# First raw-semaphore version of a LoRA residual followed by paged grouped-query attention, with hi/lo float32r matmuls and a software-pipelined loop over 64 (KV head, batch) units

A Trainium2 kernel in raw Bass, reviewed for correctness before it was run.

## The reference

~~~python
import numpy as np
import jax
import jax.numpy as jnp
def _softmax(x, axis=-1):
    return jax.nn.softmax(x, axis=axis)
def _gelu(x):
    return jax.nn.gelu(x, approximate=True)
def _silu(x):
    return jax.nn.silu(x)
def _sigmoid(x):
    return jax.nn.sigmoid(x)
def _layernorm(x, axis=-1, eps=1e-05):
    m = jnp.mean(x, axis=axis, keepdims=True)
    v = jnp.var(x, axis=axis, keepdims=True)
    return (x - m) / jnp.sqrt(v + eps)
def _scatter_add(tgt, idx, src, axis=0):
    return tgt.at[idx].add(src)
def _segment_sum(src, seg, n):
    return jax.ops.segment_sum(src, seg, n)
kernel_name = 'mk_cond_resid_d2_seqx_r8_66e575'
def setup_inputs(seed: int=0):
    np.random.seed(seed)
    _w = jnp.asarray
    def _rec_inputs():
        import jax
        import jax.numpy as jnp
        _rk = jax.random.key(seed)
        x = -7.109e-05 + 0.9999 * jax.random.normal(jax.random.fold_in(_rk, 1), (8, 128, 512), jnp.float32)
        _lenS = 128 - jax.random.randint(jax.random.fold_in(_rk, 7), (8,), 0, max(1, 128 // 4) + 1, jnp.int32)
        _lenS2 = 128 - jax.random.randint(jax.random.fold_in(_rk, 8), (8,), 0, max(1, 128 // 4) + 1, jnp.int32)
        itok_B_0_15 = jax.random.randint(jax.random.fold_in(_rk, 11), (8,), 0, 16, jnp.int32)
        itok_Bx16_0_63 = jax.random.randint(jax.random.fold_in(_rk, 12), (8, 16), 0, 64, jnp.int32)
        itok_B_207_1644 = jax.random.randint(jax.random.fold_in(_rk, 13), (8,), 207, 1645, jnp.int32)
        return (x, itok_B_0_15, itok_Bx16_0_63, itok_B_207_1644)
    x, itok_B_0_15, itok_Bx16_0_63, itok_B_207_1644 = _rec_inputs()
    def _L0_cond_setup():
        import jax, jax.numpy as jnp
        import numpy as np
        MAX_LORAS = 16
        IN, OUT = (512, 512)
        B, S = (8, 256)
        key = jax.random.key(seed)
        k1, k2, k3 = jax.random.split(key, 3)
        x = jax.random.normal(k1, (B, S, IN), dtype=jnp.float32)
        adapter_ids = jax.random.randint(k2, (B,), 0, MAX_LORAS)
        weight = jax.random.normal(k3, (MAX_LORAS, OUT, IN), dtype=jnp.float32) * 0.02
        return {'x': x, 'adapter_ids': adapter_ids, 'weight': weight}
    _L0_cond_all = _L0_cond_setup()
    _L0_cond_in = {k: v for k, v in _L0_cond_all.items() if k in ('weight',)}
    del _L0_cond_all
    def _L1_cond_setup():
        import jax, jax.numpy as jnp
        import numpy as np
        B, S, HID = (4, 128, 512)
        D, HQ, HK = (128, 32, 8)
        PAGES, PSIZE, NPP = (64, 32, 16)
        THETA = 10000.0
        EPS = 1e-06
        SCALE = 1.0 / float(np.sqrt(D))
        def _rmsnorm(t, w):
            var = jnp.mean(t * t, axis=-1, keepdims=True)
            return t * jax.lax.rsqrt(var + EPS) * w
        def _rope(t, pos):
            inv_freq = 1.0 / THETA ** (jnp.arange(0, D, 2, dtype=jnp.float32) / D)
            freqs = pos[..., None].astype(jnp.float32) * inv_freq
            cos = jnp.cos(freqs)[:, :, None, :]
            sin = jnp.sin(freqs)[:, :, None, :]
            t1, t2 = (t[..., :D // 2], t[..., D // 2:])
            return jnp.concatenate([t1 * cos - t2 * sin, t2 * cos + t1 * sin], axis=-1)
        key = jax.random.key(seed)
        ks = jax.random.split(key, 10)
        x = jax.random.normal(ks[0], (B, S, HID), jnp.float32)
        Wq = jax.random.normal(ks[1], (HQ * D, HID), jnp.float32) * 0.02
        Wk = jax.random.normal(ks[2], (HK * D, HID), jnp.float32) * 0.02
        Wv = jax.random.normal(ks[3], (HK * D, HID), jnp.float32) * 0.02
        Wo = jax.random.normal(ks[4], (HID, HQ * D), jnp.float32) * 0.02
        q_norm_w = jax.random.uniform(ks[5], (D,), jnp.float32)
        k_norm_w = jax.random.uniform(ks[6], (D,), jnp.float32)
        k_cache = jax.random.normal(ks[7], (PAGES, PSIZE, HK, D), jnp.float32)
        v_cache = jax.random.normal(ks[8], (PAGES, PSIZE, HK, D), jnp.float32)
        block_table = jnp.arange(B * NPP, dtype=jnp.int32).reshape(B, NPP)
        cache_seqlens = jax.random.randint(ks[9], (B,), 0, 475).astype(jnp.int32)
        return dict(x=x, Wq=Wq, Wk=Wk, Wv=Wv, Wo=Wo, q_norm_w=q_norm_w, k_norm_w=k_norm_w, k_cache=k_cache, v_cache=v_cache, block_table=block_table, cache_seqlens=cache_seqlens)
    _L1_cond_all = _L1_cond_setup()
    _L1_cond_in = {k: v for k, v in _L1_cond_all.items() if k in ('Wq', 'Wk', 'Wv', 'Wo', 'q_norm_w', 'k_norm_w', 'k_cache', 'v_cache')}
    del _L1_cond_all
    return {'x': x, 'itok_B_0_15': itok_B_0_15, 'itok_Bx16_0_63': itok_Bx16_0_63, 'itok_B_207_1644': itok_B_207_1644, 'L0_cond_weight': _L0_cond_in['weight'], 'L1_cond_Wq': _L1_cond_in['Wq'], 'L1_cond_Wk': _L1_cond_in['Wk'], 'L1_cond_Wv': _L1_cond_in['Wv'], 'L1_cond_Wo': _L1_cond_in['Wo'], 'L1_cond_q_norm_w': _L1_cond_in['q_norm_w'], 'L1_cond_k_norm_w': _L1_cond_in['k_norm_w'], 'L1_cond_k_cache': _L1_cond_in['k_cache'], 'L1_cond_v_cache': _L1_cond_in['v_cache']}
def reference(x, itok_B_0_15, itok_Bx16_0_63, itok_B_207_1644, L0_cond_weight, L1_cond_Wq, L1_cond_Wk, L1_cond_Wv, L1_cond_Wo, L1_cond_q_norm_w, L1_cond_k_norm_w, L1_cond_k_cache, L1_cond_v_cache):
    import jax
    import jax.numpy as jnp
    def _L0_cond_ref(x, adapter_ids, weight):
        import jax, jax.numpy as jnp
        import numpy as np
        MAX_LORAS = 16
        IN, OUT = (512, 512)
        B, S = (8, 256)
        w = weight[adapter_ids]
        return jnp.einsum('bsi,boi->bso', x, w)
    def _L1_cond_ref(x, Wq, Wk, Wv, Wo, q_norm_w, k_norm_w, k_cache, v_cache, block_table, cache_seqlens):
        import jax, jax.numpy as jnp
        import numpy as np
        B, S, HID = (4, 128, 512)
        D, HQ, HK = (128, 32, 8)
        PAGES, PSIZE, NPP = (64, 32, 16)
        THETA = 10000.0
        EPS = 1e-06
        SCALE = 1.0 / float(np.sqrt(D))
        def _rmsnorm(t, w):
            var = jnp.mean(t * t, axis=-1, keepdims=True)
            return t * jax.lax.rsqrt(var + EPS) * w
        def _rope(t, pos):
            inv_freq = 1.0 / THETA ** (jnp.arange(0, D, 2, dtype=jnp.float32) / D)
            freqs = pos[..., None].astype(jnp.float32) * inv_freq
            cos = jnp.cos(freqs)[:, :, None, :]
            sin = jnp.sin(freqs)[:, :, None, :]
            t1, t2 = (t[..., :D // 2], t[..., D // 2:])
            return jnp.concatenate([t1 * cos - t2 * sin, t2 * cos + t1 * sin], axis=-1)
        bsz, seqlen, _ = x.shape
        q = jnp.einsum('bsd,ed->bse', x, Wq).reshape(bsz, seqlen, HQ, D)
        k = jnp.einsum('bsd,ed->bse', x, Wk).reshape(bsz, seqlen, HK, D)
        v = jnp.einsum('bsd,ed->bse', x, Wv).reshape(bsz, seqlen, HK, D)
        q = _rmsnorm(q, q_norm_w)
        k = _rmsnorm(k, k_norm_w)
        pos = cache_seqlens[:, None] + jnp.arange(seqlen)[None, :]
        q = _rope(q, pos)
        k = _rope(k, pos)
        L = NPP * PSIZE
        kc = k_cache[block_table].reshape(bsz, L, HK, D)
        vc = v_cache[block_table].reshape(bsz, L, HK, D)
        k_all = jnp.concatenate([kc, k], axis=1)
        v_all = jnp.concatenate([vc, v], axis=1)
        valid_c = jnp.arange(L)[None, :] < cache_seqlens[:, None]
        valid = jnp.concatenate([valid_c, jnp.ones((bsz, seqlen), dtype=bool)], axis=1)
        rep = HQ // HK
        k_all = jnp.repeat(k_all, rep, axis=2)
        v_all = jnp.repeat(v_all, rep, axis=2)
        scores = jnp.einsum('bqhd,bkhd->bhqk', q, k_all) * SCALE
        scores = jnp.where(valid[:, None, None, :], scores, -1e+30)
        probs = jax.nn.softmax(scores, axis=-1)
        o = jnp.einsum('bhqk,bkhd->bqhd', probs, v_all)
        o = o.reshape(bsz, seqlen, HQ * D)
        return jnp.einsum('bse,de->bsd', o, Wo)
    x = x + _L0_cond_ref(x, itok_B_0_15, L0_cond_weight)
    x = x + _L1_cond_ref(x, L1_cond_Wq, L1_cond_Wk, L1_cond_Wv, L1_cond_Wo, L1_cond_q_norm_w, L1_cond_k_norm_w, L1_cond_k_cache, L1_cond_v_cache, itok_Bx16_0_63, itok_B_207_1644)
    return x
_drawn_inputs = setup_inputs
def setup_inputs(seed=0):
    import zlib
    import numpy as np
    out = dict(_drawn_inputs(seed))
    spreads = {}
    factors = {'L1_cond_Wk': 8.0,
     'L1_cond_Wv': 35.381,
     'L1_cond_q_norm_w': 3.166,
     'L1_cond_k_norm_w': 22.24,
     'L1_cond_k_cache': 8.0,
     'L1_cond_v_cache': 8.0}
    for name, (base, spread) in spreads.items():
        noise = np.random.default_rng([zlib.crc32(name.encode()), seed]).standard_normal(out[name].shape)
        drawn = base * np.exp(spread * noise) if base else spread * noise
        out[name] = jnp.asarray(drawn.astype(out[name].dtype))
    for name, factor in factors.items():
        out[name] = (out[name] * factor).astype(out[name].dtype)
    return out
~~~

## The kernel

A first version; none has passed the check yet.

The kernel computes both residual layers in one launch. A gathered per-batch weight matmul updates `acc`. Eight KV heads by eight batches then run projection, RMS norm, RoPE, masked softmax over 512 paged keys plus 128 new ones, and the output projection back into `acc`. Most large products are three float32r matmuls on hi/lo halves, to stay near fp32 accuracy. A small `Queue`/`Marks` layer turns named dependencies into semaphore values, so unit `u`'s attention overlaps unit `u+1`'s projections and the remaining LoRA batches.

~~~python
from contextlib import ExitStack
import numpy as np
import concourse.bass as bass
from concourse import mybir
F32 = mybir.dt.float32
F32R = mybir.dt.float32r
BF16 = mybir.dt.bfloat16
I32 = mybir.dt.int32
ALU = mybir.AluOpType
ACT = mybir.ActivationFunctionType
P = 128
NB = 8
NK = 8
G = 4
HID = 512
D = 128
NT = 4
KEYS = 640
NU = NB * NK
SCALE = 1.0 / float(np.sqrt(D))
EPS = 1e-6
WC = 1024
NWC = 5
MAGIC = 12582912.0
TWO_PI_1 = 6.28125
TWO_PI_2 = 0.0019350051879882812
TWO_PI_3 = 3.0199159819567027e-07
HALF_PI = 1.5707963267948966
PI_IN = 3.1415925
class Marks:
    def __init__(self):
        self.at = {}
        self.count = {}
    def put(self, name, sem, step):
        assert name not in self.at, name
        self.count[id(sem)] = self.count.get(id(sem), 0) + step
        if name is not None:
            self.at[name] = (sem, self.count[id(sem)])
    def step(self, sem, step):
        self.count[id(sem)] = self.count.get(id(sem), 0) + step
class Queue:
    def __init__(self, marks, sem):
        self.marks, self.sem, self.items = marks, sem, []
    def add(self, fn, name=None, after=()):
        if name is not None:
            self.marks.put(name, self.sem, 1)
        self.items.append((fn, [a for a in after if a is not None], self.sem if name else None, 1))
    def dma(self, fn, sem, name=None, after=()):
        if name is None:
            self.marks.step(sem, 16)
        else:
            self.marks.put(name, sem, 16)
        self.items.append((fn, [a for a in after if a is not None], sem, 16))
    def emit(self, eng):
        seen = {}
        for fn, after, sem, step in self.items:
            for a in after:
                s, v = self.marks.at[a]
                if seen.get(id(s), 0) < v:
                    eng.wait_ge(s, v)
                    seen[id(s)] = v
            ins = fn(eng)
            if sem is not None:
                ins.then_inc(sem, step)
def build(nc, x, xt, lw, wall, kv, ids, table, lens, qw, kw, inv, iota, rows, out):
    with ExitStack() as ctx:
        def sb(name, shape, dt=F32):
            return ctx.enter_context(nc.sbuf_tensor(name, shape, dt))
        def pb(name, shape, dt=F32):
            return ctx.enter_context(nc.psum_tensor(name, shape, dt))
        def sem(name):
            return ctx.enter_context(nc.semaphore(name))
        xh = sb("xh", [P, 4, NB * P], F32R)
        xl = sb("xl", [P, 4, NB * P], F32R)
        acc = sb("acc", [P, NB, HID])
        wh = sb("wh", [P, NWC * WC], F32R)
        wl = sb("wl", [P, NWC * WC], F32R)
        wraw = sb("wraw", [P, 2, WC])
        xts = sb("xts", [P, 2, 4, P])
        lws = sb("lws", [P, 4, HID])
        tab = sb("tab", [P, NB, 4, D])
        mask = sb("mask", [P, NB, KEYS], BF16)
        raw = sb("raw", [P, 2, NT, 2 * D])
        qkv = sb("qkv", [P, 768])
        m1 = sb("m1", [P, G, D])
        m2 = sb("m2", [P, G, D])
        k1 = sb("k1", [P, D])
        k2 = sb("k2", [P, D])
        sqd = sb("sqd", [P, D])
        qh = sb("qh", [P, G * P], F32R)
        ql = sb("ql", [P, G * P], F32R)
        kh = sb("kh", [P, KEYS], F32R)
        kl = sb("kl", [P, KEYS], F32R)
        vh = sb("vh", [P, 2, NT + 1, D], F32R)
        vl = sb("vl", [P, 2, NT + 1, D], F32R)
        pr = sb("pr", [P, G, KEYS])
        pth = sb("pth", [P, 3, G * P], F32R)
        ptl = sb("ptl", [P, 3, G * P], F32R)
        oh = sb("oh", [P, G * P], F32R)
        ol = sb("ol", [P, G * P], F32R)
        ident = sb("ident", [P, P])
        ssq = sb("ssq", [P, 2, 8])
        var = sb("var", [P, 2, 8])
        rst = sb("rst", [P, 2, 8])
        mhalf = sb("mhalf", [P, 8])
        mx = sb("mx", [P, 2, G])
        nb = sb("nb", [P, 2, G])
        sm = sb("sm", [P, 2, G])
        rc = sb("rc", [P, 2, G])
        lensb = sb("lensb", [P, NB], I32)
        idsb = sb("idsb", [P, NB], I32)
        tabb = sb("tabb", [P, NB * NT], I32)
        rowsb = sb("rowsb", [P, 4])
        lenf = sb("lenf", [P, NB])
        posf = sb("posf", [P, NB])
        idf = sb("idf", [P, NB])
        tabf = sb("tabf", [P, NB * NT])
        kidx = sb("kidx", [P, NK, NB * NT], I32)
        lidx = sb("lidx", [P, NB, 4], I32)
        inv_s = m1[:, 0, 0:64]
        qw_s = m1[:, 1, :]
        kw_s = m1[:, 2, :]
        ang = pr[:, 0, 0:512].rearrange("p (b f) -> p b f", b=NB)
        rnd = pr[:, 1, 0:512].rearrange("p (b f) -> p b f", b=NB)
        sn = pr[:, 2, 0:512].rearrange("p (b f) -> p b f", b=NB)
        cs = pr[:, 3, 0:512].rearrange("p (b f) -> p b f", b=NB)
        iot = qkv[:, 0:KEYS]
        S = pb("S", [P, 2, 2, 512])
        T = pb("T", [P, 2, 512])
        M = pb("M", [P, 2, 512])
        s_pe, s_act, s_dve, s_pool = sem("s_pe"), sem("s_act"), sem("s_dve"), sem("s_pool")
        d_small = sem("d_small")
        d_w = [sem("d_w0"), sem("d_w1")]
        d_x = [sem("d_x0"), sem("d_x1")]
        d_lw = sem("d_lw")
        d_raw = [sem("d_raw0"), sem("d_raw1")]
        d_out = sem("d_out")
        marks = Marks()
        PE, AC, DV, PO, SP = (Queue(marks, s) for s in (s_pe, s_act, s_dve, s_pool, None))
        def bc(src, n):
            return src.unsqueeze(0).broadcast_to([P, n])
        SP.dma(lambda e: e.dma_start(idsb[:, :], bc(ids, NB)), d_small)
        SP.dma(lambda e: e.dma_start(rowsb[:, :], rows), d_small)
        for g in range(4):
            SP.dma(lambda e, g=g: e.dma_start(
                tabb[32 * g:32 * g + 32, :],
                table[g:g + 1, :].broadcast_to([32, NB * NT])), d_small)
        SP.dma(lambda e: e.dma_start(lensb[:, :], bc(lens, NB)), d_small)
        SP.dma(lambda e: e.dma_start(inv_s, inv), d_small)
        SP.dma(lambda e: e.dma_start(qw_s, bc(qw, D)), d_small)
        SP.dma(lambda e: e.dma_start(kw_s, bc(kw, D)), d_small)
        SP.dma(lambda e: e.dma_start(iot, iota), d_small, "small")
        def load_x(b):
            after = (f"L0mm{b - 2}",) if b >= 2 else ()
            SP.dma(lambda e: e.dma_start(xts[:, b % 2, :, :], xt[b]), d_x[b % 2], after=after)
            SP.dma(lambda e: e.dma_start(acc[:, b, :], x[b]), d_x[b % 2], f"x{b}")
        def load_w(hk, c):
            i = NWC * hk + c
            after = (f"Whi{i - 2}", f"Wlo{i - 2}") if i >= 2 else ()
            SP.dma(lambda e: e.dma_start(wraw[:, i % 2, :], wall[hk, :, c * WC:(c + 1) * WC]),
                   d_w[i % 2], f"W{i}", after)
        PO.add(lambda e: e.memset(ident[:, :], 0.0), "id0")
        PO.add(lambda e: e.affine_select(out=ident[:, :], in_=ident[:, :], compare_op=ALU.not_equal,
                                         fill=1.0, base=0, pattern=[[-1, P]], channel_multiplier=1),
               "ident", ("id0",))
        PO.add(lambda e: e.memset(mhalf[:, :], -0.5), "mhalf")
        DV.add(lambda e: e.tensor_copy(idf[:, :], idsb[:, :]), "idf", ("small",))
        for t in range(4):
            DV.add(lambda e, t=t: e.tensor_scalar(lidx[:, :, t], idf[:, :], 512.0, rowsb[:, 2:3],
                                                  ALU.mult, ALU.add) if t == 0 else
                   e.tensor_scalar(lidx[:, :, t], lidx[:, :, 0], float(128 * t), None, ALU.add),
                   f"lidx{t}", ("idf",) if t == 0 else ("lidx0",))
        DV.add(lambda e: e.tensor_copy(tabf[:, :], tabb[:, :]), "tabf", ("small",))
        DV.add(lambda e: e.tensor_scalar(kidx[:, 0, :], tabf[:, :], 32.0, rowsb[:, 1:2],
                                         ALU.mult, ALU.add), "kidx0", ("tabf",))
        for h in range(1, NK):
            DV.add(lambda e, h=h: e.tensor_scalar(kidx[:, h, :], kidx[:, 0, :], float(2048 * h), None,
                                                  ALU.add), f"kidx{h}", ("kidx0",))
        DV.add(lambda e: e.tensor_copy(lenf[:, :], lensb[:, :]), "lenf", ("small",))
        DV.add(lambda e: e.tensor_scalar(posf[:, :], lenf[:, :], rowsb[:, 0:1], None, ALU.add),
               "posf", ("lenf",))
        for b in range(NB):
            DV.add(lambda e, b=b: e.tensor_scalar(ang[:, b, :], inv_s, posf[:, b:b + 1], None,
                                                  ALU.mult), f"ang{b}", ("posf", "small"))
        DV.add(lambda e: e.tensor_scalar(rnd, ang, float(1.0 / (2 * np.pi)), MAGIC, ALU.mult,
                                         ALU.add), "rnd0", (f"ang{NB - 1}",))
        DV.add(lambda e: e.tensor_scalar(rnd, rnd, -MAGIC, None, ALU.add), "rnd1", ("rnd0",))
        prev = "rnd1"
        for i, c in enumerate((TWO_PI_1, TWO_PI_2, TWO_PI_3)):
            DV.add(lambda e, c=c: e.scalar_tensor_tensor(out=ang, in0=rnd, scalar=-c, in1=ang,
                                                         op0=ALU.mult, op1=ALU.add),
                   f"red{i}", (prev,))
            prev = f"red{i}"
        DV.add(lambda e: e.tensor_scalar(ang, ang, PI_IN, -PI_IN, ALU.min, ALU.max), "red", (prev,))
        DV.add(lambda e: e.tensor_scalar(rnd, ang, -1.0, None, ALU.mult), "neg", ("red",))
        DV.add(lambda e: e.tensor_tensor(rnd, rnd, ang, ALU.max), "abs", ("neg",))
        DV.add(lambda e: e.tensor_scalar(rnd, rnd, -1.0, HALF_PI, ALU.mult, ALU.add), "carg", ("abs",))
        AC.add(lambda e: e.activation(sn, ang, ACT.Sin), "sin", ("red",))
        AC.add(lambda e: e.activation(cs, rnd, ACT.Sin), "cos", ("carg",))
        for b in range(NB):
            DV.add(lambda e, b=b: e.tensor_scalar(mask[:, b, :], iot, lenf[:, b:b + 1], -1e30,
                                                  ALU.is_ge, ALU.mult), f"mask{b}", ("lenf", "small"))
        def halves(ap):
            return ap.rearrange("p (a f) -> p a f", a=2)
        for n, (w, s) in enumerate(((qw_s, SCALE), (kw_s, 1.0))):
            for a in range(2):
                wv = w[:, 64 * a:64 * a + 64].unsqueeze(1).broadcast_to([P, NB, 64])
                DV.add(lambda e, n=n, a=a, wv=wv, s=s: e.scalar_tensor_tensor(
                    out=tab[:, :, 2 * n, 64 * a:64 * a + 64], in0=cs, scalar=s, in1=wv,
                    op0=ALU.mult, op1=ALU.mult), f"tabc{n}{a}", ("cos",))
                DV.add(lambda e, n=n, a=a, wv=wv, s=s: e.scalar_tensor_tensor(
                    out=tab[:, :, 2 * n + 1, 64 * a:64 * a + 64], in0=sn, scalar=-s if a else s,
                    in1=wv, op0=ALU.mult, op1=ALU.mult), f"tabs{n}{a}", ("sin",))
        def if_(cond, name):
            return name if cond else None
        def three(e, o, lh, ll, rh, rl, first, last):
            e.matmul(o, lh, rh, start=first, stop=False)
            e.matmul(o, lh, rl, start=False, stop=False)
            return e.matmul(o, ll, rh, start=False, stop=last)
        def split_w(hk, c, lo_on):
            i = NWC * hk + c
            free = {0: "projq", 1: "projq", 2: "projkv", 3: "y", 4: "y"}[c]
            last = if_(hk > 0, f"{free}{NB * hk - 1}")
            sl = slice(c * WC, (c + 1) * WC)
            AC.add(lambda e: e.activation(wh[:, sl], wraw[:, i % 2, :], ACT.Copy), f"Whi{i}",
                   (f"W{i}", last))
            lo_on.add(lambda e: e.tensor_tensor(wl[:, sl], wraw[:, i % 2, :],
                                                wh[:, sl].bitcast(F32), ALU.subtract),
                      f"Wlo{i}", (f"W{i}", f"Whi{i}", last))
        def gather_l0(b):
            for t in range(4):
                PO.dma(lambda e, t=t: e.indirect_dma_start(
                    out=lws[:, t, :], out_offset=None, in_=lw,
                    in_offset=bass.IndirectOffsetOnAxis(ap=lidx[:, b, t:t + 1], axis=0)),
                    d_lw, f"lw{b}" if t == 3 else None,
                    (f"lidx{t}", if_(b > 0, f"L0mm{b - 1}")))
        def l0_mm(b, free):
            def f(e):
                for t in range(4):
                    i = e.matmul(S[:, 0, 0, :], xts[:, b % 2, t, :], lws[:, t, :],
                                 start=(t == 0), stop=(t == 3))
                return i
            PE.add(f, f"L0mm{b}", (f"x{b}", f"lw{b}", free))
        def l0_add(b):
            DV.add(lambda e: e.tensor_tensor(acc[:, b, :], acc[:, b, :], S[:, 0, 0, :], ALU.add),
                   f"L0add{b}", (f"L0mm{b}", f"x{b}"))
        def l0_t(b, free):
            def f(e):
                for t in range(4):
                    i = e.transpose(S[:, 0, 1, t * P:(t + 1) * P], acc[:, b, t * P:(t + 1) * P],
                                    ident[:, :])
                return i
            PE.add(f, f"L0T{b}", (f"L0add{b}", "ident", free))
        def l0_hi(b):
            src = S[:, 0, 1, :].rearrange("p (t n) -> p t n", t=4)
            AC.add(lambda e: e.activation(xh[:, :, b * P:(b + 1) * P], src, ACT.Copy), f"xh{b}",
                   (f"L0T{b}",))
        def l0_lo(b):
            src = S[:, 0, 1, :].rearrange("p (t n) -> p t n", t=4)
            DV.add(lambda e: e.tensor_tensor(xl[:, :, b * P:(b + 1) * P], src,
                                             xh[:, :, b * P:(b + 1) * P].bitcast(F32), ALU.subtract),
                   f"xl{b}", (f"xh{b}", f"L0T{b}"))
        def gather_kv(v):
            hk, b = divmod(v, NB)
            for t in range(NT):
                PO.dma(lambda e, t=t: e.indirect_dma_start(
                    out=raw[:, v % 2, t, :], out_offset=None, in_=kv,
                    in_offset=bass.IndirectOffsetOnAxis(ap=kidx[:, hk, NT * b + t:NT * b + t + 1],
                                                        axis=0)),
                    d_raw[v % 2], f"raw{v}" if t == NT - 1 else None,
                    (f"kidx{hk}", if_(v >= 2, f"kcT{v - 2}"), if_(v >= 2, f"Vlo{v - 2}")))
        def pe_projq(v):
            hk, b = divmod(v, NB)
            def f(e):
                for t in range(4):
                    xs = slice(b * P, (b + 1) * P)
                    ws = slice(t * 512, (t + 1) * 512)
                    i = three(e, M[:, 0, :], xh[:, t, xs], xl[:, t, xs], wh[:, ws], wl[:, ws],
                              t == 0, t == 3)
                return i
            PE.add(f, f"projq{v}", (f"xl{b}", f"xh{b}", f"Whi{NWC * hk}", f"Whi{NWC * hk + 1}",
                                    f"Wlo{NWC * hk}", f"Wlo{NWC * hk + 1}", if_(v >= 2, f"ol{v - 2}")))
        def pe_projkv(v):
            hk, b = divmod(v, NB)
            def f(e):
                for t in range(4):
                    xs = slice(b * P, (b + 1) * P)
                    ws = slice(2048 + t * 256, 2048 + (t + 1) * 256)
                    i = three(e, M[:, 1, 0:256], xh[:, t, xs], xl[:, t, xs], wh[:, ws], wl[:, ws],
                              t == 0, t == 3)
                return i
            PE.add(f, f"projkv{v}", (f"Whi{NWC * hk + 2}", f"Wlo{NWC * hk + 2}",
                                     if_(v >= 1, f"ql{v - 1}")))
        def pe_kct(v):
            def f(e):
                for t in range(NT):
                    i = e.transpose(T[:, 0, t * P:(t + 1) * P], raw[:, v % 2, t, 0:D], ident[:, :])
                return i
            PE.add(f, f"kcT{v}", (f"raw{v}", "ident", if_(v >= 2, f"ptl{v - 2},4")))
        def pe_knt(v):
            PE.add(lambda e: e.transpose(T[:, 1, 0:P], k1[:, :], ident[:, :]), f"knT{v}",
                   (f"kadd{v}", if_(v >= 2, f"ptl{v - 2},3")))
        def pe_qt(v):
            def f(e):
                for r in range(G):
                    i = e.transpose(M[:, 1, r * P:(r + 1) * P], m1[:, r, :], ident[:, :])
                return i
            PE.add(f, f"qT{v}", (f"qadd{v}", f"copykv{v}"))
        def pe_s(u, g):
            s = g % 2
            def f(e):
                for a in range(2):
                    ks = slice(320 * a, 320 * a + 320)
                    qs = slice(g * P, (g + 1) * P)
                    i = three(e, S[:, s, a, 0:320], qh[:, qs], ql[:, qs], kh[:, ks], kl[:, ks],
                              True, True)
                return i
            prev = f"max{u},{g - 2}" if g >= 2 else if_(u >= 1, f"max{u - 1},{g + 2}")
            l0 = if_(g == 0 and u + 1 < NB, f"xl{u + 1}")
            PE.add(f, f"S{u},{g}", (f"qh{u}", f"ql{u}", f"kch{u}", f"kcl{u}", f"knh{u}", f"knl{u}",
                                    prev, l0))
        def pe_t(u, t):
            def f(e):
                for g in range(G):
                    i = e.transpose(T[:, t % 2, g * P:(g + 1) * P], pr[:, g, t * P:(t + 1) * P],
                                    ident[:, :])
                return i
            if t >= 2:
                free = f"ptl{u},{t - 2}"
            elif u + 1 < NU:
                free = f"kcl{u + 1}" if t == 0 else f"knl{u + 1}"
            else:
                free = f"ptl{u - 1},{4 if t == 0 else 3}"
            PE.add(f, f"T{u},{t}", (f"norm{u},3", free))
        def pe_pv(u, t):
            j = (5 * u + t) % 3
            PE.add(lambda e: three(e, M[:, 0, :], vh[:, u % 2, t, :], vl[:, u % 2, t, :],
                                   pth[:, j, :], ptl[:, j, :], t == 0, t == 4),
                   f"PV{u},{t}", (f"pth{u},{t}", f"ptl{u},{t}", f"Vlo{u}", f"vnl{u}",
                                  if_(u >= 1, f"yadd{u - 1}"), if_(u + 1 < NU, f"copyq{u + 1}")))
        def pe_y(u):
            hk = u // NB
            def f(e):
                for r in range(G):
                    ws = slice(3072 + r * 512, 3072 + (r + 1) * 512)
                    os_ = slice(r * P, (r + 1) * P)
                    i = three(e, M[:, 0, :], oh[:, os_], ol[:, os_], wh[:, ws], wl[:, ws],
                              r == 0, r == 3)
                return i
            PE.add(f, f"y{u}", (f"oh{u}", f"ol{u}", f"Whi{NWC * hk + 3}", f"Whi{NWC * hk + 4}",
                                f"Wlo{NWC * hk + 3}", f"Wlo{NWC * hk + 4}",
                                if_(u + 2 < NU, f"copyq{u + 2}")))
        def ac_copyq(v):
            AC.add(lambda e: e.activation(qkv[:, 0:512], M[:, 0, :], ACT.Copy), f"copyq{v}",
                   (f"projq{v}", if_(v >= 1, f"qm2{v - 1}"),
                    f"mask{NB - 1}" if v == 0 else None))
            for r in range(G):
                AC.add(lambda e, r=r: e.activation(sqd[:, :], qkv[:, r * D:(r + 1) * D], ACT.Square,
                                                   accum_out=ssq[:, v % 2, r:r + 1]),
                       f"sq{v},{r}", (f"copyq{v}",))
        def ac_copykv(v):
            AC.add(lambda e: e.activation(qkv[:, 512:768], M[:, 1, 0:256], ACT.Copy), f"copykv{v}",
                   (f"projkv{v}", if_(v >= 1, f"km2{v - 1}"), if_(v >= 1, f"vnl{v - 1}"),
                    f"mask{NB - 1}" if v == 0 else None))
            AC.add(lambda e: e.activation(sqd[:, :], qkv[:, 512:640], ACT.Square,
                                          accum_out=ssq[:, v % 2, 4:5]), f"sq{v},4", (f"copykv{v}",))
        def ac_exp(u, g):
            AC.add(lambda e: e.activation(pr[:, g, :], pr[:, g, :], ACT.Exp,
                                          bias=nb[:, u % 2, g:g + 1], scale=rst[:, u % 2, g:g + 1],
                                          accum_out=sm[:, u % 2, g:g + 1]),
                   f"exp{u},{g}", (f"nb{u},{g}", f"rst{u}"))
        def ac_kch(v):
            AC.add(lambda e: e.activation(kh[:, 0:512], T[:, 0, :], ACT.Copy), f"kch{v}",
                   (f"kcT{v}", if_(v >= 1, f"S{v - 1},3")))
        def ac_knh(v):
            AC.add(lambda e: e.activation(kh[:, 512:640], T[:, 1, 0:P], ACT.Copy), f"knh{v}",
                   (f"knT{v}",))
        def ac_qh(v):
            AC.add(lambda e: e.activation(qh[:, :], M[:, 1, :], ACT.Copy), f"qh{v}", (f"qT{v}",))
        def ac_pth(u, t):
            i = 5 * u + t
            j = i % 3
            w = f"PV{(i - 3) // 5},{(i - 3) % 5}" if i >= 3 else None
            AC.add(lambda e: e.activation(pth[:, j, :], T[:, t % 2, :], ACT.Copy), f"pth{u},{t}",
                   (f"T{u},{t}", w))
        def ac_oh(u):
            AC.add(lambda e: e.activation(oh[:, :], M[:, 0, :], ACT.Copy), f"oh{u}",
                   (f"PV{u},4",))
        def dv_max(u, g):
            b = u % NB
            DV.add(lambda e: e.tensor_tensor_reduce(
                pr[:, g, :].rearrange("p (a n) -> p a n", a=2), S[:, g % 2, :, 0:320],
                mask[:, b, :].rearrange("p (a n) -> p a n", a=2), 1.0, -3e38, ALU.add, ALU.max,
                mx[:, u % 2, g:g + 1]), f"max{u},{g}",
                (f"S{u},{g}", f"mask{b}", f"T{u - 1},4" if u else None))
            DV.add(lambda e: e.tensor_scalar(nb[:, u % 2, g:g + 1], mx[:, u % 2, g:g + 1],
                                             rst[:, u % 2, g:g + 1], -1.0, ALU.mult, ALU.mult),
                   f"nb{u},{g}", (f"max{u},{g}", f"rst{u}"))
        def dv_rcp(u, g):
            DV.add(lambda e: e.reciprocal(rc[:, u % 2, g:g + 1], sm[:, u % 2, g:g + 1]),
                   f"rcp{u},{g}", (f"exp{u},{g}",))
        def dv_ropeq(v):
            b = v % NB
            t = qkv[:, 0:512].rearrange("p (r d) -> p r d", r=G)
            c = tab[:, b, 0, :].unsqueeze(1).broadcast_to([P, G, D])
            s = tab[:, b, 1, :].unsqueeze(1).broadcast_to([P, G, D])
            DV.add(lambda e: e.tensor_tensor(m1[:, :, :], t, c, ALU.mult), f"qm1{v}",
                   (f"copyq{v}", if_(v >= 1, f"qT{v - 1}"), "tabc11", "tabs11"))
            DV.add(lambda e: e.tensor_tensor(m2[:, :, :], t, s, ALU.mult), f"qm2{v}",
                   (f"copyq{v}", if_(v >= 1, f"qadd{v - 1}")))
        def dv_ropek(v):
            b = v % NB
            t = qkv[:, 512:640]
            r = rst[:, v % 2, 4:5]
            DV.add(lambda e: e.scalar_tensor_tensor(out=k1[:, :], in0=t, scalar=r, in1=tab[:, b, 2, :],
                                                    op0=ALU.mult, op1=ALU.mult), f"km1{v}",
                   (f"copykv{v}", f"rst{v}", if_(v >= 1, f"knT{v - 1}"), "tabc11", "tabs11"))
            DV.add(lambda e: e.scalar_tensor_tensor(out=k2[:, :], in0=t, scalar=r, in1=tab[:, b, 3, :],
                                                    op0=ALU.mult, op1=ALU.mult), f"km2{v}",
                   (f"copykv{v}", f"rst{v}"))
            DV.add(lambda e: e.tensor_tensor(k1[:, 0:64], k1[:, 0:64], k2[:, 64:128], ALU.add),
                   None, (f"km2{v}",))
            DV.add(lambda e: e.tensor_tensor(k1[:, 64:128], k1[:, 64:128], k2[:, 0:64], ALU.add),
                   f"kadd{v}", (f"km2{v}",))
        def dv_kcl(v):
            DV.add(lambda e: e.tensor_tensor(kl[:, 0:512], T[:, 0, :], kh[:, 0:512].bitcast(F32),
                                             ALU.subtract), f"kcl{v}",
                   (f"kch{v}", if_(v >= 1, f"S{v - 1},3")))
        def dv_knl(v):
            DV.add(lambda e: e.tensor_tensor(kl[:, 512:640], T[:, 1, 0:P],
                                             kh[:, 512:640].bitcast(F32), ALU.subtract),
                   f"knl{v}", (f"knh{v}",))
        def dv_ql(v):
            DV.add(lambda e: e.tensor_tensor(ql[:, :], M[:, 1, :], qh[:, :].bitcast(F32),
                                             ALU.subtract), f"ql{v}", (f"qh{v}",))
        def dv_ptl(u, t):
            j = (5 * u + t) % 3
            DV.add(lambda e: e.tensor_tensor(ptl[:, j, :], T[:, t % 2, :], pth[:, j, :].bitcast(F32),
                                             ALU.subtract), f"ptl{u},{t}", (f"pth{u},{t}",))
        def dv_ol(u):
            DV.add(lambda e: e.tensor_tensor(ol[:, :], M[:, 0, :], oh[:, :].bitcast(F32),
                                             ALU.subtract), f"ol{u}", (f"oh{u}",))
        def dv_yadd(u):
            b = u % NB
            DV.add(lambda e: e.tensor_tensor(acc[:, b, :], acc[:, b, :], M[:, 0, :], ALU.add),
                   f"yadd{u}", (f"y{u}", if_(u < NB, f"L0T{b}")))
        def po_norm(u, g):
            PO.add(lambda e: e.tensor_scalar(pr[:, g, :], pr[:, g, :], rc[:, u % 2, g:g + 1], 1.0,
                                             ALU.mult, ALU.mult), f"norm{u},{g}", (f"rcp{u},{g}",))
        def po_vsplit(v):
            src = raw[:, v % 2, :, D:2 * D]
            war = if_(v >= 2, f"PV{v - 2},4")
            PO.add(lambda e: e.tensor_scalar(vh[:, v % 2, 0:NT, :], src, 1.0, 1.0, ALU.mult,
                                             ALU.mult), f"Vhi{v}", (f"raw{v}", war))
            PO.add(lambda e: e.tensor_tensor(vl[:, v % 2, 0:NT, :], src,
                                             vh[:, v % 2, 0:NT, :].bitcast(F32), ALU.subtract),
                   f"Vlo{v}", (f"Vhi{v}",))
        def po_vnew(v):
            src = qkv[:, 640:768]
            PO.add(lambda e: e.tensor_scalar(vh[:, v % 2, NT, :], src, 1.0, 1.0, ALU.mult,
                                             ALU.mult), f"vnh{v}",
                   (f"copykv{v}", if_(v >= 2, f"PV{v - 2},4")))
            PO.add(lambda e: e.tensor_tensor(vl[:, v % 2, NT, :], src,
                                             vh[:, v % 2, NT, :].bitcast(F32), ALU.subtract),
                   f"vnl{v}", (f"vnh{v}",))
        def po_qadd(v):
            PO.add(lambda e: e.tensor_tensor(m1[:, :, 0:64], m1[:, :, 0:64], m2[:, :, 64:128],
                                             ALU.add), None, (f"qm2{v}",))
            PO.add(lambda e: e.tensor_tensor(m1[:, :, 64:128], m1[:, :, 64:128], m2[:, :, 0:64],
                                             ALU.add), f"qadd{v}", (f"qm2{v}",))
        def po_rst(v):
            s = slice(0, 5)
            PO.add(lambda e: e.tensor_scalar(var[:, v % 2, s], ssq[:, v % 2, s], 1.0 / D, EPS,
                                             ALU.mult, ALU.add), f"var{v}", (f"sq{v},4",))
            PO.add(lambda e: e.tensor_tensor(rst[:, v % 2, s], var[:, v % 2, s], mhalf[:, s],
                                             ALU.pow), f"rst{v}", (f"var{v}", "mhalf"))
        load_x(0)
        load_w(0, 0)
        load_w(0, 1)
        load_x(1)
        gather_l0(0)
        gather_kv(0)
        l0_mm(0, None)
        l0_add(0)
        l0_t(0, None)
        l0_hi(0)
        l0_lo(0)
        gather_l0(1)
        split_w(0, 0, DV)
        split_w(0, 1, PO)
        load_w(0, 2)
        split_w(0, 2, DV)
        load_w(0, 3)
        load_w(0, 4)
        for u in range(-1, NU):
            v = u + 1
            real, nxt = u >= 0, v < NU
            lb = u + 2
            l0 = lb < NB
            hk, b = divmod(u, NB)
            if v + 1 < NU:
                gather_kv(v + 1)
            if real and b == NB - 2 and hk + 1 < NK:
                for c in range(2):
                    load_w(hk + 1, c)
            if real and b == NB - 1 and hk + 1 < NK:
                for c in range(2, 4):
                    load_w(hk + 1, c)
            if real and b == 0 and hk > 0:
                load_w(hk, 4)
            if u >= 1:
                ac_oh(u - 1)
            if real:
                pe_s(u, 0)
                pe_s(u, 1)
                dv_max(u, 0)
                ac_exp(u, 0)
            if u >= 1:
                dv_ol(u - 1)
            if real:
                dv_max(u, 1)
                ac_exp(u, 1)
                dv_rcp(u, 0)
                po_norm(u, 0)
                if b == NB - 1 and hk + 1 < NK:
                    split_w(hk + 1, 0, DV)
                    split_w(hk + 1, 1, DV)
            if nxt:
                pe_projq(v)
                ac_copyq(v)
                po_vsplit(v)
            if real:
                dv_rcp(u, 1)
                po_norm(u, 1)
            if nxt:
                dv_ropeq(v)
                po_qadd(v)
            if real:
                pe_s(u, 2)
                dv_max(u, 2)
                ac_exp(u, 2)
                if b == NB - 1 and hk + 1 < NK:
                    split_w(hk + 1, 2, PO)
            if nxt:
                pe_projkv(v)
                ac_copykv(v)
                po_rst(v)
            if real:
                dv_rcp(u, 2)
                po_norm(u, 2)
                pe_s(u, 3)
                dv_max(u, 3)
                ac_exp(u, 3)
            if nxt:
                pe_kct(v)
                dv_ropek(v)
            if real:
                dv_rcp(u, 3)
                po_norm(u, 3)
            if nxt:
                po_vnew(v)
                ac_kch(v)
                dv_kcl(v)
            if l0:
                l0_mm(lb, f"max{u},2" if real else "xl0")
                l0_add(lb)
                if lb + 1 < NB:
                    gather_l0(lb + 1)
                    load_x(lb + 1)
            if u >= 1:
                pe_y(u - 1)
                dv_yadd(u - 1)
                if u - 1 >= NU - NB:
                    bb = (u - 1) % NB
                    SP.dma(lambda e, bb=bb: e.dma_start(out[bb], acc[:, bb, :]), d_out, f"out{bb}",
                           (f"yadd{u - 1}",))
            if l0:
                l0_t(lb, None)
                l0_hi(lb)
                l0_lo(lb)
            if nxt:
                pe_knt(v)
                pe_qt(v)
                ac_knh(v)
                ac_qh(v)
                dv_knl(v)
                dv_ql(v)
            if real and b == 0:
                split_w(hk, 3, PO)
                split_w(hk, 4, PO)
            if real:
                pe_t(u, 0)
                pe_t(u, 1)
                for t in range(5):
                    pe_pv(u, t)
                    if t + 2 < 5:
                        pe_t(u, t + 2)
                    ac_pth(u, t)
                    dv_ptl(u, t)
        u = NU - 1
        ac_oh(u)
        dv_ol(u)
        pe_y(u)
        dv_yadd(u)
        bb = NB - 1
        SP.dma(lambda e: e.dma_start(out[bb], acc[:, bb, :]), d_out, f"out{bb}", (f"yadd{u}",))
        block = ctx.enter_context(nc.Block())
        @block.sync
        def _(e):
            SP.emit(e)
            e.wait_ge(d_out, 16 * NB)
        @block.gpsimd
        def _(e):
            PO.emit(e)
        @block.scalar
        def _(e):
            AC.emit(e)
        @block.vector
        def _(e):
            DV.emit(e)
        @block.tensor
        def _(e):
            PE.emit(e)
def kernel(x, itok_B_0_15, itok_Bx16_0_63, itok_B_207_1644, L0_cond_weight, L1_cond_Wq, L1_cond_Wk,
           L1_cond_Wv, L1_cond_Wo, L1_cond_q_norm_w, L1_cond_k_norm_w, L1_cond_k_cache,
           L1_cond_v_cache):
    import concourse.bacc as bacc
    from concourse.bass_utils import run_bass_kernel_spmd
    c = np.ascontiguousarray
    x = np.asarray(x)
    wq, wk, wv, wo = (np.asarray(w) for w in (L1_cond_Wq, L1_cond_Wk, L1_cond_Wv, L1_cond_Wo))
    def by_head(w, n):
        return w.reshape(NK, n, 4, P).transpose(0, 3, 2, 1)
    wq_h = by_head(wq, 512).reshape(NK, P, 2048)
    wkv_h = np.concatenate([by_head(wk, 128), by_head(wv, 128)], axis=3).reshape(NK, P, 1024)
    wo_h = wo.reshape(HID, NK, G, D).transpose(1, 3, 2, 0).reshape(NK, P, 2048)
    kc, vc = (np.asarray(a).transpose(2, 0, 1, 3) for a in (L1_cond_k_cache, L1_cond_v_cache))
    inv = (np.float32(1.0) / np.float32(10000.0) ** (np.arange(0, D, 2, dtype=np.float32) /
                                                    np.float32(D))).astype(np.float32)
    iota = np.where(np.arange(KEYS) < 512, np.arange(KEYS), -1.0e9).astype(np.float32)
    p = np.arange(P)
    rows = np.stack([p, p % 32, p, p], axis=1).astype(np.float32)
    arrays = {
        "x": c(x),
        "xt": c(x.reshape(NB, P, 4, P).transpose(0, 3, 2, 1)),
        "lw": c(np.asarray(L0_cond_weight).transpose(0, 2, 1).reshape(16 * HID, HID)),
        "wall": c(np.concatenate([wq_h, wkv_h, wo_h], axis=2)),
        "kv": c(np.stack([kc, vc], axis=3).reshape(NK * 2048, 2 * D)),
        "ids": c(np.asarray(itok_B_0_15)),
        "table": c(np.asarray(itok_Bx16_0_63).reshape(NB * NT, 4).transpose(1, 0)),
        "lens": c(np.asarray(itok_B_207_1644)),
        "qw": c(np.asarray(L1_cond_q_norm_w)),
        "kw": c(np.asarray(L1_cond_k_norm_w)),
        "inv": c(np.broadcast_to(inv, (P, 64))),
        "iota": c(np.broadcast_to(iota, (P, KEYS))),
        "rows": c(rows),
    }
    nc = bacc.Bacc("TRN2", target_bir_lowering=False, num_devices=1)
    ins = {}
    args = []
    for name, a in arrays.items():
        ins[f"in_{name}"] = a
        args.append(nc.dram_tensor(f"in_{name}", a.shape, mybir.dt.from_np(a.dtype),
                                   kind="ExternalInput").ap())
    o = nc.dram_tensor("out_0", (NB, P, HID), F32, kind="ExternalOutput").ap()
    build(nc, *args, o)
    r = run_bass_kernel_spmd(nc, [ins], core_ids=[0])
    return r.results[0]["out_0"]
~~~

## The check

The check is the build for the chip, then a run in the instruction-level simulator with its race detector on. The run must end, and the outputs must be finite and agree with the reference within bounds. The ways it can end:

A. it passes
B. a data race: two accesses to the same memory (SBUF, PSUM or DRAM) that nothing orders, a PSUM bank conflict among them
C. a semaphore race: a wait that different increments can meet, or an increment or clear that is not ordered with a wait and can change what the wait sees
D. deadlock or hang: instructions wait on each other for ever, whether the build finds the cycle, the simulator stops, or the run times out
E. NaN or inf turns up in an output or on the way
F. wrong values: finite, but they differ from the reference by more than the check allows
G. a read of memory that was never written or still holds another tile's data, or an access out of bounds
H. the build refuses the kernel: no space, an operand or instruction that the hardware rules do not allow, or a check of the builder such as low-precision accumulation
I. the chip stops the program with an error

## The review, before the run

**Space.** The SBUF tensors sum to about 202,640 bytes per partition (197.9 KiB). The Trainium skill page on SBUF gives about 208 KiB usable. S, T and M take 4+2+2 PSUM banks, which is exactly 8.

**Deadlock.** Almost every `after` names an item created earlier. There are three exceptions.
- `pe_pv(u,t)` and `pe_t(u,t+2)` precede `ac_pth`/`dv_ptl`, but these need only `T{u,t}` and the PV three steps back, which are already ahead on PE.
- `load_w(hk+1,2..3)` at `b == 7` waits on `Whi`/`Wlo` chunks split later in that iteration. Their inputs W were queued at `b == 6`, and nothing those splits need sits behind them on SP.

Every awaited name exists and none repeats.

**Semaphore counts.**
- `small` is the eleventh DMA on its semaphore, value 176, so it means all eleven.
- `d_x`, `d_w` and `d_raw` alternate by parity. The next user of a parity waits on consumers of the previous one (`L0mm{b-2}`, `Whi/Wlo{i-2}`, `kcT/Vlo{v-2}`).
- `d_lw` is gated by `L0mm{b-1}`.
- `d_out` is awaited only at its total, 128.

**PSUM.**
- M bank 0: `projq{v}` waits `ol{v-2}`, `y{u}` waits `copyq{u+2}`, and PV waits `yadd{u-1}` and `copyq{u+1}`. `projq1` has no explicit wait, but `S0,0` ahead of it waits `qh0`, which follows `copyq0`.
- M bank 1: `projkv` waits `ql{v-1}`, and `qT` waits `copykv`.
- T: `kcT`/`knT` wait `ptl{v-2},4` and `,3`; `T{u},0/1` wait `kcl`/`knl`; later ones wait `ptl{u},{t-2}`.
- S: each slot waits the matching `max`. `L0mm` waits `max{u},2`, and `S{u},0` waits `xl{u+1}`.
- ACT and DVE readers of one bank are chained: hi copy first, then the subtract that waits on it.

**SBUF reuse.**
- `pr` is rewritten only after `T{u-1},4`.
- `pth` has three slots and waits PV three steps back; `ptl` follows `pth`.
- `knh`, `knl`, `qh`, `ql` have no direct wait on old S reads, but `knT`/`qT` follow `S{v-1},3` on PE.
- `oh` waits `PV{u},4`, which follows `y{u-1}`.
- `rst{v}` follows `sq{v},4`, behind every `exp{v-2}` on ACT.
- Weight chunks wait for the previous head's last `projq`, `projkv` or `y`.
- Setup aliases hold: `copyq0` waits `mask7` before overwriting the iota, and `qm1` waits `tabc11`/`tabs11` before overwriting `qw`/`kw` in `m1`.

**Same-engine reads after writes.** The Vector page says program order alone does not make these safe. The code waits explicitly (`nb` on `max`, `rst` on `var`, `Vlo` on `Vhi`) or through a round trip (`yadd{u}` through `y{u}`, whose PV waited `yadd{u-1}`). Two spots rest on in-order completion: the unnamed first halves of `kadd`/`qadd`, and the discarded `sqd` written repeatedly by ACT. Nothing reads `sqd`.

**Layout.** `kidx` = page*32 + p%32 + 2048*head, at most 16383 of 16384 rows. `lidx` stays below 8192. Table rows map partition group g to page 4t+g. The column ranges of `wall` match projq, projkv and y. The RoPE signs work out through `-s if a else s`. GpSimd never touches PSUM, and no DVE op has two PSUM inputs.

**Uninitialised reads.** `max` reads only the 320 written columns per bank. `ssq` columns 0:5 are all written before `var`.

**Numerics.** The mask is -1e30 in bf16 and finite; the q rstd is positive and applied in the exp scale with a matching bias. At least 207 cached keys and all new keys are valid. Angles reach about 1771 rad, so n is about 282 and n*6.28125 is exact. The clamp keeps Sin inside ±pi. The dropped lo*lo term is tiny.

**Least trusted place.** The instruction forms: positional `tensor_tensor_reduce` with PSUM and bf16 inputs, `ALU.pow` on GpSimd, and GpSimd writing float32r. After that, the unsynchronised `sqd` rewrites. No line contradicts any of them.

Chances: A 0.64, B 0.10, C 0.02, D 0.03, E 0.02, F 0.06, G 0.02, H 0.10, I 0.01

Forecast: A

## The result

The version failed with a data race.

~~~text
RaceCondition: Single-core race (core 0)
WRITE(sqd) without proper synchronization with prior op WRITE(sqd) which is Activation instruction #8, but this WRITE is only synchronized with Activation instructions through #7.
Prior Instruction I-2718 : ACT Activation wait:S[s_act]>=7 out=[dt.float32@sqd_set:[[128, 128], [1, 128]], dt.float32@ssq_set:[[16, 128], [1, 1]]] in=[dt.float32@qkv_set:[[768, 128], [1, 128]], 0, 1, 0] func=ActivationFunctionType.Square  update:S[s_act]++1
Current Instruction I-2719 : ACT Activation out=[dt.float32@sqd_set:[[128, 128], [1, 128]], dt.float32@ssq_set+1:[[16, 128], [1, 1]]] in=[dt.float32@qkv_set+128:[[768, 128], [1, 128]], 0, 1, 0] func=ActivationFunctionType.Square  update:S[s_act]++1
~~~

## The repair

A later version passed the same check. Against the failing version:

~~~diff
--- before.py
+++ after.py
@@ -86,7 +86,7 @@
         m2 = sb("m2", [P, G, D])
         k1 = sb("k1", [P, D])
         k2 = sb("k2", [P, D])
-        sqd = sb("sqd", [P, D])
+        sqd = sb("sqd", [P, G + 1, D])
         qh = sb("qh", [P, G * P], F32R)
         ql = sb("ql", [P, G * P], F32R)
         kh = sb("kh", [P, KEYS], F32R)
@@ -355,14 +355,14 @@
                    (f"projq{v}", if_(v >= 1, f"qm2{v - 1}"),
                     f"mask{NB - 1}" if v == 0 else None))
             for r in range(G):
-                AC.add(lambda e, r=r: e.activation(sqd[:, :], qkv[:, r * D:(r + 1) * D], ACT.Square,
+                AC.add(lambda e, r=r: e.activation(sqd[:, r, :], qkv[:, r * D:(r + 1) * D], ACT.Square,
                                                    accum_out=ssq[:, v % 2, r:r + 1]),
                        f"sq{v},{r}", (f"copyq{v}",))
         def ac_copykv(v):
             AC.add(lambda e: e.activation(qkv[:, 512:768], M[:, 1, 0:256], ACT.Copy), f"copykv{v}",
                    (f"projkv{v}", if_(v >= 1, f"km2{v - 1}"), if_(v >= 1, f"vnl{v - 1}"),
                     f"mask{NB - 1}" if v == 0 else None))
-            AC.add(lambda e: e.activation(sqd[:, :], qkv[:, 512:640], ACT.Square,
+            AC.add(lambda e: e.activation(sqd[:, G, :], qkv[:, 512:640], ACT.Square,
                                           accum_out=ssq[:, v % 2, 4:5]), f"sq{v},4", (f"copykv{v}",))
         def ac_exp(u, g):
             AC.add(lambda e: e.activation(pr[:, g, :], pr[:, g, :], ACT.Exp,
~~~

## Which parts matter

Each of these was run through the same check:

- only the part of the repair at lines 89 to 89 (from `sqd = sb("sqd", [P, D])`) of the failing version: was refused by the build ("AssertionError: activation free size mismatch: AP[0] has 640 elements per partition, AP[1] has 128 elements per partition /   line 615, in build: @block.scalar /   line 617, in _: AC.emit(e)")
- only the part of the repair at lines 358 to 358 (from `AC.add(lambda e, r=r: e.activation(sqd[:, :], qkv[:, r * D:(r + 1) * D`) of the failing version: was refused by the build ("IndexError: too many indices for AP: access pattern is 2-dimensional, but 3 were indexed /   line 615, in build: @block.scalar /   line 617, in _: AC.emit(e)")
- only the part of the repair at lines 365 to 365 (from `AC.add(lambda e: e.activation(sqd[:, :], qkv[:, 512:640], ACT.Square,`) of the failing version: was refused by the build ("IndexError: too many indices for AP: access pattern is 2-dimensional, but 3 were indexed /   line 615, in build: @block.scalar /   line 617, in _: AC.emit(e)")
- the repair without its part at lines 89 to 89 (from `sqd = sb("sqd", [P, D])`) of the failing version: was refused by the build ("IndexError: too many indices for AP: access pattern is 2-dimensional, but 3 were indexed /   line 615, in build: @block.scalar /   line 617, in _: AC.emit(e)")
- the repair without its part at lines 358 to 358 (from `AC.add(lambda e, r=r: e.activation(sqd[:, :], qkv[:, r * D:(r + 1) * D`) of the failing version: was refused by the build ("AssertionError: activation free size mismatch: AP[0] has 640 elements per partition, AP[1] has 128 elements per partition /   line 615, in build: @block.scalar /   line 617, in _: AC.emit(e)")
- the repair without its part at lines 365 to 365 (from `AC.add(lambda e: e.activation(sqd[:, :], qkv[:, 512:640], ACT.Square,`) of the failing version: was refused by the build ("AssertionError: activation free size mismatch: AP[0] has 640 elements per partition, AP[1] has 128 elements per partition /   line 615, in build: @block.scalar /   line 617, in _: AC.emit(e)")

## Why

**The lines at fault.** `ac_copyq` queues four activations that all write one buffer:

`AC.add(lambda e, r=r: e.activation(sqd[:, :], qkv[:, r * D:(r + 1) * D], ACT.Square,`

Each has the same dependency list, `(f"copyq{v}",)`. No square names the one before it. `Queue.emit` issues a wait only under `if seen.get(id(s), 0) < v:`, so the first square waits for `copyq{v}` and the other three emit no wait at all.

**How the message comes about.** The named items of the ACT queue begin, in code order:

- `sin` 1, `cos` 2, `xh0` 3
- `Whi0` 4, `Whi1` 5, `Whi2` 6
- `copyq0` 7, `sq0,0` 8, `sq0,1` 9

The prior instruction carries `wait:S[s_act]>=7`, which is the wait on `copyq0`. It is Activation instruction #8, so it is `sq0,0`. The current instruction writes `ssq_set+1` and reads `qkv_set+128`, so it is `sq0,1`, and it has no wait field. ACT has therefore been synchronised with its own work only through #7, while #8 may still be writing the same 128 columns of `sqd`. The checker reports two unordered writes. The fact that both sit on one engine's queue does not count as order.

**How far the race reaches.** By reading, it lies among `sq{v},0` to `sq{v},3` in each unit. The fifth square was already ordered. For unit 0, `copykv0` is 12, and `sq0,4` waits for 12, which cannot be reached before squares 8 to 11 have finished. The first square of the next unit is also ordered: `exp{v},0` stands earlier on ACT and waits for `rst{v}`, which follows `var{v}`, which waits for `sq{v},4`. The tool stopped at the first pair, so the later pairs were not reported.

**The repair.** `sqd` becomes `[P, G + 1, D]`, and each square writes its own slot: `sqd[:, r, :]` for the queries and `sqd[:, G, :]` for the key. Squares of one unit then share no bytes. A slot is written again only in the next unit, behind the `exp`/`rst`/`var` chain above. This removes the conflict itself and does not merely hide it from the checker. No wait was added.

The partial runs do not rank the three edits. Each part alone, and the repair without any one part, was refused by the build, either for indexing a 2-dimensional tensor with three indices or for 640 elements against 128. They are one change. Giving the key square a slot of its own follows from the new shape; by the count above it had no race to cure. Reusing slot 0 there was not run.

A different cure would leave the buffer alone and add `sq{v},{r-1}` to the dependencies of each square with r > 0. That was not run.

**Other suspicions.** The repair touches nothing else and the later version passed. So the `tensor_tensor_reduce` form, the GpSimd `pow`, the unnamed `kadd`/`qadd` halves, the PSUM sharing and the numerics all stood up to this check.

## On a chip

Probably only the checker objects: in the code `sqd` appears only as an activation output and is never read, and the sums that are used go to separate columns of `ssq`, so whichever write to `sqd` lands last changes no result. The Trainium skill's VectorE page measures that program order fails to protect a same-engine read after a write, but nothing shown measures two ScalarE writes to the same SBUF bytes on silicon.

## The review in hindsight

The review found the spot and let it go. It wrote: "Two spots rest on in-order completion: the unnamed first halves of `kadd`/`qadd`, and the discarded `sqd` written repeatedly by ACT. Nothing reads `sqd`." Later it listed "the unsynchronised `sqd` rewrites" among the least trusted places, yet forecast A with B at 0.10.

The unchecked assumption was that a buffer without a reader cannot race. Letter B covers any two accesses that nothing orders, and two writes are enough. The section was headed "Same-engine reads after writes", and the repeated write was set aside there without looking for a wait between the writes.

Pairing the two spots also blurred a real difference. The two halves of `kadd` write disjoint columns, `0:64` and `64:128`, and the check accepted the next named increment as covering both. The four squares write identical columns. Carrying the `seen` test in `emit` through the loop `for r in range(G)` would have shown that squares 1 to 3 emit no wait, and counting ACT marks up to `copyq0` gives the 7 in the message.

## What to carry to other kernels

In a raw-semaphore kernel, treat a discarded output, such as the elementwise result of an activation kept only for its `accum_out`, as a real write. List every pair of writes to it and find the wait between them, even when both are on one engine and nothing reads the buffer. Where a helper drops waits already seen, work out which waits are actually emitted in a loop whose trips share one dependency. Separate slots, with their reuse ordered, removed the conflict here; a wait on the previous trip is the other candidate, and it was not run.
